# A change to a kernel

A Trainium2 kernel in Tile. Each change is traced through the code before it is run; then its result is given, and at the end why.

## The inputs

The reference program's inputs, by name, type and shape:

~~~text
x: float32 [8, 512, 256]
cond_256: float32 [8, 64]
L0_cond_attn_gamma_w: float32 [256, 64]
L0_cond_attn_beta_w: float32 [256, 64]
L0_cond_W_q: float32 [256, 256]
L0_cond_W_k: float32 [256, 256]
L0_cond_W_v: float32 [256, 256]
L0_cond_W_o: float32 [256, 256]
L0_cond_attn_alpha_w: float32 [256, 64]
L0_cond_ffn_gamma_w: float32 [256, 64]
L0_cond_ffn_beta_w: float32 [256, 64]
L0_cond_gate_w: float32 [1024, 256]
L0_cond_hidden_w: float32 [1024, 256]
L0_cond_out_w: float32 [256, 1024]
L0_cond_out_b: float32 [256]
L0_cond_ffn_alpha_w: float32 [256, 64]
L1_cond_weight: float32 [256]
L1_cond_bias: float32 [256]
L1_cond_lin_w: float32 [256, 64]
L1_cond_lin_b: float32 [256]
~~~

## The kernel

This version passes the check below. Lines that stand in the diff are not repeated here, as marked.

~~~python
from contextlib import ExitStack
import numpy as np
import concourse.bacc as bacc
import concourse.bass as bass
import concourse.tile as tile
from concourse import mybir
from concourse._compat import with_exitstack
from concourse.bass_utils import run_bass_kernel_spmd
from concourse.masks import make_identity
F32 = mybir.dt.float32
F32R = mybir.dt.float32r
I32 = mybir.dt.int32
AF = mybir.ActivationFunctionType
ALU = mybir.AluOpType
AX = mybir.AxisListType
PSUM = bass.MemoryType.PSUM
P = 128
B, L, D = 8, 512, 256
H, DH = 16, 16
DP = 32
VB = 2 * DH + 2
DT = 64
DHID = 4 * D
NC = L // P
NCC = D // P
NF = DHID // P
NCH = 2 * B
L2 = L // 2
HS, KQ = 64, 59
EPS_RMS = 1e-6
EPS_LN = 1e-5
SCALE = 0.25
LEAD = 13
RAMP = 9
T_H = (0, 3, 0, 0, 3)
# ... lines 36 to 47 stand in the diff
    nc = tc.nc
    const = ctx.enter_context(tc.tile_pool(name="const", bufs=1))
    work = ctx.enter_context(tc.tile_pool(name="work", bufs=1))
    small = ctx.enter_context(tc.tile_pool(name="small", bufs=3))
    psum = ctx.enter_context(tc.tile_pool(name="psum", bufs=7, space=PSUM))
    avp = ctx.enter_context(tc.tile_pool(name="avp", bufs=1, space=PSUM))
    dram = ctx.enter_context(tc.tile_pool(name="dram", bufs=1, space=bass.MemoryType.DRAM))
    def bank(name):
        return psum.tile([P, L], F32, tag="bank", name=name)
    def raw_tile(shape, name):
        return work.tile(shape, F32, tag="hT", name=name, bufs=HTB)
    xn_of, x1_of, ob_of = {}, {}, []
    rows_dma, rows_done, pool_mark = [], [], []
    def load(dst, src):
        if pool_mark and not rows_done:
            with tc.issue_after(pool_mark[-1]):
                nc.gpsimd.dma_start(out=dst, in_=src)
        elif rows_dma:
            with tc.issue_after(rows_dma[-1]):
                nc.sync.dma_start(out=dst, in_=src)
        else:
            nc.sync.dma_start(out=dst, in_=src)
    def load_xn(b, half):
        src = a["x"][b].rearrange("(p c) d -> p c d", c=NC)[:, 2 * half : 2 * half + 2]
        if b < 2:
            if half == 0:
                tag, bufs = (("e", EB), ("x1", 2))[b]
                xn_of[b] = work.tile([P, NC, D], F32, tag=tag, name=f"xn{b}", bufs=bufs)
            dst = xn_of[b][:, 2 * half : 2 * half + 2]
        else:
            dst = xn_of[b] = work.tile([P, 2, D], F32, tag="xn", name=f"xn{b}_{half}")
        load(dst, src)
    def load_x1(b):
        x1_of[b] = work.tile([P, NC, D], F32, tag="x1", name=f"x1_{b}", bufs=2)
        load(x1_of[b], a["x"][b].rearrange("(p c) d -> p c d", c=NC))
    for half in range(2):
        load_xn(0, half)
    tT = const.tile([DT + 1, B], F32, name="tT")
    load(tT, a["tT"])
    conda = work.tile([DT + 1, 4 * D], F32, tag="e", name="conda", bufs=EB)
    load(conda, a["condw"][:, : 4 * D])
    wraw = {}
    def load_weight(n):
        wraw[n] = raw_tile([P, NCC, D], f"raw_{n}")
        load(wraw[n], a[n].rearrange("(c p) e -> p c e", p=P))
    for n in ("wq", "wk", "wv"):
        load_weight(n)
    gbT = const.tile([P, 4 * NCC, B], F32, name="gbT")
    NB = 4
    qk2 = [const.tile([P, 2, 2, L], F32R, name=f"qk2_{i}") for i in range(NB)]
    mhalf = const.tile([P, NC], F32, name="mhalf")
    nc.gpsimd.memset(mhalf, -0.5)
    ident = const.tile([P, P], F32, name="ident")
    make_identity(nc, ident)
    def clear_rows(i, engine):
        engine.memset(qk2[i][:, 0].bitcast(F32), 0.0)
        engine.memset(qk2[i][:, 1].bitcast(F32), 1.0)
    clear_rows(0, nc.vector)
    clear_rows(1, nc.gpsimd)
    identr = const.tile([P, P], F32R, name="identr")
    nc.vector.tensor_copy(identr, ident)
    vaug = [const.tile([P, NC * H // 2 * VB + 1], F32, name=f"vaug{i}") for i in range(2)]
    def split(hi, lo, src, hi_engine, lo_engine):
        if hi_engine is nc.scalar:
            nc.scalar.copy(hi, src)
        else:
            hi_engine.tensor_copy(hi, src)
        return lo_engine.tensor_tensor(lo, src, hi.bitcast(F32), ALU.subtract)
    def products(out, pairs):
        n = len(pairs)
        for i, (lh, ll, rh, rl) in enumerate(pairs):
# ... lines 119 to 124 stand in the diff
        if rows_dma:
            pool_mark.append(mark.ins)
        return y
    def squares(ss, src, n, split_squares=False):
        for c in range(n):
            sq = work.tile([P, D], F32, tag="sq", name="sq", bufs=1)
            x, s = src[:, c, :], ss[:, c : c + 1]
            if split_squares and c >= n // 2:
                sq = work.tile([P, D], F32, tag="xs", name="sq")
                nc.vector.scalar_tensor_tensor(sq, x, 1.0, x, ALU.mult, ALU.mult, accum_out=s)
            else:
                nc.scalar.activation(sq, x, AF.Square, accum_out=s)
    def rms_scale(ss, n, tag):
        v = small.tile([P, n], F32, tag=f"ms{tag}", name="ms")
        nc.vector.tensor_scalar(v, ss, 1.0 / D, EPS_RMS, ALU.mult, ALU.add)
        return rsqrt(v, n, tag)
    def normed(dst, src, n, tag, split_squares=False):
        ss = small.tile([P, n], F32, tag=f"ss{tag}", name="ss")
        squares(ss, src, n, split_squares)
        r = rms_scale(ss, n, tag)
        for c in range(n):
            nc.vector.tensor_scalar(dst[:, c, :], src[:, c, :], r[:, c : c + 1], None, ALU.mult)
    def transposed(xs, hi, lo, b, gb0, name, lo_engine):
        ps = bank(f"ps_t{name}").rearrange("p (k l) -> p k l", k=NCC)
        for cc in range(NCC):
            for c in range(2):
                nc.tensor.transpose(
                    ps[:, cc, c * P : (c + 1) * P], xs[:, c, cc * P : (cc + 1) * P], ident
                )
        for cc in range(NCC):
            gamma = gbT[:, gb0 + cc, b : b + 1]
            beta = gbT[:, gb0 + NCC + cc, b : b + 1]
            xf = work.tile([P, L2], F32, tag="xf", name="xf", bufs=3)
            nc.scalar.activation(xf, ps[:, cc], AF.Identity, bias=beta, scale=gamma)
            split(hi[:, cc], lo[:, cc], xf, nc.vector, lo_engine)
    w2p = {}
    def weight_parts(n, hi_engine, lo_engine):
        w2p[n] = tuple(const.tile([P, NCC, D], F32R, name=f"{n}_{i}") for i in "hl")
        return split(*w2p[n], wraw.pop(n), hi_engine, lo_engine)
    def conditions(k):
        ps = bank("ps_gb")
        n = 2 * NCC
        for i in range(k * n, (k + 1) * n):
            nc.tensor.matmul(
                ps[:, (i - k * n) * B : (i - k * n + 1) * B],
                lhsT=conda[:, i * P : (i + 1) * P],
                rhs=tT,
                start=True,
                stop=True,
            )
        nc.scalar.copy(
            gbT[:, k * n : (k + 1) * n].rearrange("p i b -> p (i b)"), ps[:, : n * B]
        )
    xT_of, stage, al_of = {}, {}, {}
    def parts_tile(name):
        return work.tile([P, 2, NCC, L], F32R, tag="T", name=name)
    r_rows = dram.tile([B, L], F32, name="r_rows")
    r_of = {}
    def prep_norm(b):
        if b < 2:
            normed(xn_of[b], xn_of[b], NC, "a", b == 0)
            return
        ss = small.tile([P, NC], F32, tag="ssa", name="ss")
        squares(ss[:, :2], xn_of[b], 2)
        load_xn(b, 1)
        squares(ss[:, 2:], xn_of[b], 2)
        r = rms_scale(ss, NC, "a")
        load(r_rows[b].rearrange("(p c) -> p c", c=NC), r)
        r_of[b] = work.tile([P, L], F32, tag="rb", name=f"rb{b}")
        load(r_of[b], r_rows[b].partition_broadcast(P))
    def prep_transpose(b, half):
        if half == 0:
            xT_of[b] = parts_tile(f"xT{b}")
        t = xT_of[b][:, :, :, half * L2 : (half + 1) * L2]
        if b < 2:
            xs = xn_of[b][:, 2 * half : 2 * half + 2]
            engine = nc.gpsimd if b else nc.vector
            transposed(xs, t[:, 0], t[:, 1], b, 0, f"a{b}_{half}", engine)
            return
        r = r_of[b].rearrange("p (l c) -> p c l", c=NC)[:, 2 * half : 2 * half + 2]
        for cc in range(NCC):
            gamma, beta = gbT[:, cc, b : b + 1], gbT[:, NCC + cc, b : b + 1]
            xf = work.tile([P, L2], F32, tag="xf", name="xf", bufs=3)
            nc.scalar.dma_start(out=xf, in_=a["xT"][b, half, cc])
            x2 = xf.rearrange("p (c l) -> p c l", c=2)
# ... lines 210 to 240 stand in the diff
        dst = qk2[g % NB].rearrange("(r f) i u l -> r f i u l", f=4)
        for u in us:
            rows = slice((2 * gp + u) * 2 * DH, (2 * gp + u + 1) * 2 * DH)
            for f, parts in enumerate((t[:, 1:3], t[:, 1::2], t[:, 0::2])):
                d = nc.sync.dma_start(
# ... lines 246 to 270 stand in the diff
    def unit(i):
        g, r = divmod(i, 8)
        return (g, r // 2, r % 2) if g else (g, r % 4, r // 4)
    nmax, nparts = {}, {}
    def max_unit(i):
        g, qc, u = unit(i)
        if i % 8 == 0:
            nmax[g] = small.tile([P, 2, 2, NC], F32, tag="nm", name=f"nm{i}", bufs=2)
        t = qk2[g % NB]
        for j in range(2):
            ps = bank(f"ps_m{i}_{j}")
            rows = slice(j * HS, j * HS + KQ)
            nc.tensor.matmul(
                ps,
                lhsT=t[rows, 0, u, qc * P : (qc + 1) * P],
                rhs=t[rows, 1, u, :],
                start=True,
                stop=True,
            )
            nc.vector.tensor_reduce(
                nmax[g][:, u, j, qc : qc + 1], ps, AX.X, ALU.max, negate=True
            )
        if i % 8 == 7 and g > 0:
            max_split(g)
    def max_split(g, us=slice(2)):
        if g not in nparts:
            nparts[g] = small.tile([P, 2, 2, 2, NC], F32R, tag="nhl", name=f"nhl{g}", bufs=2)
        t = nparts[g][:, us]
        return split(t[:, :, :, 0], t[:, :, :, 1], nmax[g][:, us], nc.vector, nc.vector)
    def max_rows(g, us=(0, 1)):
        if g >= GD:
            m = small.tile([P, 32], F32, tag="mt", name=f"mt{g}", bufs=2)
            nc.vector.transpose(m, nparts[g].rearrange("p u j t c -> p (u j t c)").bitcast(F32))
            src = dram.tile([8, NC, NC, 32], F32, tag="max", name=f"max{g}", bufs=4)
            nc.sync.dma_start(out=src.rearrange("r c q x -> q (r c) x"), in_=m)
            src = src.rearrange("(u j t) c q x -> j t u (c q x)", u=2, j=2)
            for j in range(2):
                r = j * HS + KQ
                d = nc.sync.dma_start(
                    out=qk2[g % NB][r : r + 5 : 4, 0].bitcast(F32), in_=src[j]
                )
            rows_dma.append(d.ins)
            return
        t = nparts[g][:, us[0] : us[-1] + 1].rearrange("p u j t c -> p (u j t) c")
        n = 4 * len(us)
        ps = bank(f"ps_mt{g}_{us[0]}").bitcast(F32R)[:n]
        for qc in range(NC):
            nc.tensor.transpose(
                ps[:, qc * P : (qc + 1) * P], t[:, :, qc], identr
            )
        m = work.tile([n, L], F32R, tag="mrow", name=f"mrow{g}_{us[0]}")
        nc.scalar.copy(m, ps.bitcast(F32))
        for i in range(2 * len(us)):
            u, j = us[i // 2], i % 2
            r = j * HS + KQ
            d = nc.sync.dma_start(
                out=qk2[g % NB][r : r + 5 : 4, 0, u, :].bitcast(F32),
                in_=m[2 * i : 2 * i + 2].bitcast(F32),
            )
        rows_dma.append(d.ins)
    es = {}
    def score_unit(i):
        g, kc, u = unit(i)
        t = qk2[g % NB]
        e = work.tile([P, 2, L], F32, tag="e", name=f"e{i}", bufs=EB)
        for j in range(2):
            ps = bank(f"ps_s{i}_{j}")
            rows = slice(j * HS, (j + 1) * HS)
            nc.tensor.matmul(
                ps,
                lhsT=t[rows, 1, u, kc * P : (kc + 1) * P],
                rhs=t[rows, 0, u, :],
                start=True,
                stop=True,
            )
            nc.scalar.activation(e[:, j, :], ps, AF.Exp, scale=SCALE)
        es[g, kc, u] = e
    avs, ovs, ods = {}, {}, {}
    def values(g, kc, us=(1, 0)):
        b, i = divmod(g, 4)
        if g not in avs:
            avs[g] = avp.tile([P, L], F32, tag="av", name=f"av{g}")
        for u in us:
            e = es.pop((g, kc, u))
            for j in (1, 0):
                h = 2 * u + j
                v = (kc * H // 2 + 2 * i + u) * VB + 3 * j
                nc.tensor.matmul(
                    avs[g][h * DP : (h + 1) * DP, :],
                    lhsT=vaug[b % 2][:, v : v + DP],
                    rhs=e[:, j, :],
                    start=(kc == 0),
                    stop=(kc == NC - 1),
                )
        if kc < NC - 1 or 1 not in us:
            return
        sb = work.tile([P, L], F32, tag="avsb", name=f"avsb{g}")
        nc.scalar.copy(sb, avs.pop(g))
        c, gp = divmod(i, 2)
# ... lines 370 to 433 stand in the diff
        nc.gpsimd.tensor_tensor(w2, rows[:, 0, :], rows[:, 0, :], ALU.mult)
# ... lines 435 to 443 stand in the diff
    def load_wgh(f):
        raw = raw_tile([P, 2, NCC, P], f"rawg{f}")
        load(raw, a["wgh"][f])
        split(wgh[0][:, f], wgh[1][:, f], raw, nc.scalar, nc.gpsimd)
    def load_wout(f):
        raw = raw_tile([P, 2, D], f"rawo{f}")
        load(raw, a["wout"][f : f + 2].rearrange("f p d -> p f d"))
        split(wout[0][:, f : f + 2], wout[1][:, f : f + 2], raw, nc.scalar, nc.gpsimd)
    alf, shf, abf, xs_of, fT, hTs, accs = {}, {}, {}, {}, {}, {}, {}
    cond_rows = dram.tile([B, 4 * D], F32, name="cond_rows")
    def load_condw():
        w = work.tile([DT + 1, 3 * D], F32, tag="x1", name="condw", bufs=2)
        load(w, a["condw"][:, 4 * D :])
        return w
    def condition_rows():
        al = work.tile([B, D], F32, tag="ala", name="rows_a")
        fr = work.tile([B, 3, D], F32, tag="fr", name="rows_f", bufs=2)
        for i, (dst, f) in enumerate(
            ((al, AF.Copy), (fr[:, 0, :], AF.Copy), (fr[:, 1, :], AF.Tanh))
        ):
            ps = bank(f"ps_c{i}")[:B, :D]
            nc.tensor.matmul(
                ps, lhsT=tT, rhs=w[:, i * D : (i + 1) * D], start=True, stop=True
            )
            nc.scalar.activation(dst, ps, f)
        sh = fr[:, 1, :]
        nc.gpsimd.tensor_tensor(sh, sh, rows[:B, 1, :], ALU.add)
        nc.gpsimd.tensor_tensor(sh, sh, rows[:B, 0, :], ALU.mult)
        nc.gpsimd.tensor_tensor(sh, sh, rows[:B, 1, :], ALU.add)
        nc.gpsimd.tensor_tensor(fr[:, 2, :], fr[:, 0, :], ob_of.pop(), ALU.mult)
        load(cond_rows[:, :D], al)
        load(cond_rows[:, D:], fr.rearrange("p i d -> p (i d)"))
    def ffn_rows(b):
        t = work.tile([P, 3, D], F32, tag="fr", name=f"fr{b}", bufs=2)
# ... lines 478 to 545 stand in the diff
            nc.vector.bn_stats(st[:, i, :], x2[:, i, :])
            nc.vector.bn_aggr(mv[:, i, :], st[:, i, :])
# ... lines 548 to 600 stand in the diff
        at(T_W + 2 * f, load_wgh, f)
# ... lines 602 to 608 stand in the diff
        nc.gpsimd.memset(t, 1.0)
    conditions(0)
    weight_parts("wk", nc.scalar, nc.gpsimd)
    last = weight_parts("wv", nc.scalar, nc.gpsimd)
    with tc.issue_after(last.ins):
        for i in (2, 3):
            clear_rows(i, nc.gpsimd)
# ... lines 616 to 633 stand in the diff
                    max_unit(i)
            else:
                max_unit(i)
            if i % 4 == 3:
                split0 = max_split(0, slice(i // 4, i // 4 + 1))
        for half in range(2):
# ... lines 640 to 658 stand in the diff
            if i % 2 == 1 and 11 <= i <= nu + 1:
# ... lines 660 to 665 stand in the diff
    l1 = {k[len("L1_cond_") :]: v for k, v in g.items() if k.startswith("L1_cond_")}
    tT = np.ones((DT + 1, B), np.float32)
    tT[:DT] = g["cond_256"].T
    condw = np.zeros((DT + 1, 7 * D), np.float32)
    names = ("attn_gamma_w", "attn_beta_w", "ffn_gamma_w", "ffn_beta_w", "attn_alpha_w", "ffn_alpha_w")
    for i, w in enumerate([l0[n] for n in names] + [l1["lin_w"]]):
        condw[:DT, i * D : (i + 1) * D] = w.T
# ... lines 673 to 682 stand in the diff
        "xT": xT,
        "tT": tT,
        "condw": condw,
        "wq": l0["W_q"].T,
# ... lines 687 to 693 stand in the diff
        "weight": l1["weight"],
# ... lines 695 to 701 stand in the diff
    }
    out = nc.dram_tensor("out", (B, L, D), F32, kind="ExternalOutput").ap()
    with tile.TileContext(nc, schedule_with_timeline_sim=True) as tc:
        block_kernel(tc, aps, out)
    r = run_bass_kernel_spmd(nc, [arrays], core_ids=[0])
    return r.results[0]["out"]
~~~

## The check

Each version is built for the chip and then run in the instruction-level simulator with its race detector on. The run must end, and the outputs must be finite and agree with the reference within bounds. A version can fail by a data race, a semaphore race, a deadlock, NaN or inf, wrong values, a read of memory that it has not written, or a refusal by the build. The simulator fills memory that was never written with NaN and refuses most reads of bytes that still belong to an earlier tile. Tile gives a tile its slot at its first write; tiles of one tag take their slots in the order in which the code first writes them, while other ready work may be reordered; a deadlock over slots is found when the kernel is built. The race detector takes semaphore waits and drains, with what follows from them, as order. Queue order serves between TensorE's matmuls and transposes, except in the row-tile case below; on another engine it does not order a compute instruction's write after an earlier compute instruction's read, whatever the distance. It also counts as data races, when nothing orders them, two engines on one PSUM bank and 32-partition quadrant, reads included; two matmuls from different row tiles of one tiling mode into one bank and quadrant; and two Pool instructions in which different Q7 cores both read or both write the same 16 partitions, the cores being counted from each operand's start partition. A wait on an engine's compute instruction covers its earlier compute instructions. Most reads of SBUF or PSUM bytes last written under another tensor's name are refused, padding included.

## Change 1, to the kernel above

~~~diff
--- before.py
+++ after.py
@@ -36,12 +36,15 @@
 HTB = 4
 EB = 5
 T_W = 7
-PREP = {1: (4, (8, 9), (14, 14, 23, 24), (10, 15), (14, 19, 28, 34)), 2: (-1, (12, 12), (15, 15, 22, 22), (14, 18), (16, 18, 30, 33)), 3: (-5, (11, 11), (14, 14, 24, 26), (19, 16), (15, 20, 31, 36))}
-OUT = {0: (4, 6, (7, 7), (10, 10)), 1: (3, 5, (6, 6), (9, 10))}
-FFN = {0: (22, (10, 10), (6, 8), (5, 4)), 1: (19, (10, 13), (5, 10), (7, 5)), 2: (23, (7, 8), (4, 5), (8, 5)), 3: (21, (5, 9), (4, 5), (7, 7))}
+PREP = {1: (4, (8, 9), (14, 24), 10, (14, 19, 28, 34)), 2: (-5, (11, 11), (14, 23), 18, (16, 20, 31, 36))}
+T_DEN = 3
+T_AO = 8
+T_FFN = 12
+FILL = 1450.0
 T_MR = 4
 T_MR0 = 5
 GD = 8
+AFTER = mybir.DependencyInfo(mybir.DependencyClass.Sync, mybir.DependencyReason.DATA)
 ORDERED = {mybir.EngineType.PE}
 @with_exitstack
 def block_kernel(ctx: ExitStack, tc: tile.TileContext, a: dict, out: bass.AP):
@@ -119,6 +122,39 @@
             nc.tensor.matmul(out, lhsT=lh, rhs=rh, start=(i == 0), stop=False)
             nc.tensor.matmul(out, lhsT=lh, rhs=rl, start=False, stop=False)
             nc.tensor.matmul(out, lhsT=ll, rhs=rh, start=False, stop=(i == n - 1))
+    def dual(banks, items):
+        n = len(items[0])
+        ends = []
+        def half(k, i, phase, r):
+            out, lhsT, rhs = items[k][i]
+            rows = slice(r * HS, (r + 1) * HS)
+            return nc.tensor.matmul(
+                out,
+                lhsT=lhsT[rows],
+                rhs=rhs[rows],
+                start=(phase == i == 0),
+                stop=(phase == 1 and i == n - 1),
+            )
+        for phase in range(2):
+            if phase:
+                yield None
+            for i in range(n):
+                def step(i=i, phase=phase):
+                    if phase and i == 0:
+                        tc.add_manual_dep(nc.tensor.nop().ins, ends[0].ins.name, AFTER, reason="banks")
+                    half(phase, i, phase, 0)
+                    mm = half(1 - phase, i, phase, 1)
+                    if phase == 0 and i == n - 1:
+                        ends.append(mm)
+                yield step, items[0][i][2]
+    def full(banks, items):
+        for its in items:
+            for i, (out, lhsT, rhs) in enumerate(its):
+                def step(i=i, out=out, lhsT=lhsT, rhs=rhs, n=len(its)):
+                    nc.tensor.matmul(out, lhsT=lhsT, rhs=rhs, start=(i == 0), stop=(i == n - 1))
+                yield step, rhs
+    def three(out, lh, ll, rh, rl):
+        return [(out, lh, rh), (out, lh, rl), (out, ll, rh)]
     def rsqrt(v, n, tag):
         y = small.tile([P, n], F32, tag=f"y{tag}", name=f"y{tag}")
         mark = nc.gpsimd.tensor_tensor(y, v, mhalf[:, :n], ALU.pow)
@@ -210,31 +246,22 @@
             nc.vector.scalar_tensor_tensor(x2, x2, gamma, r, ALU.mult, ALU.mult)
             hi, lo = t[:, 0, cc], t[:, 1, cc]
             nc.scalar.activation(xf, xf, AF.Identity, bias=beta)
-            split(hi, lo, xf, nc.vector, nc.gpsimd)
-    qk_ps = {}
-    def prep_qk(n, i, l0=0, l1=L):
+            split(hi, lo, xf, nc.scalar, nc.gpsimd)
+    def prep_qk(n, mode):
         b, c = divmod(n, 2)
         x = xT_of[b]
-        wh, wl = w2p[("wq", "wk")[i]]
-        if l0 == 0:
-            qk_ps[n, i] = bank(f"ps_qk{n}_{i}")
-        ps = qk_ps[n, i][:, l0:l1]
-        products(
-            ps,
-            [
-                (
-                    wh[:, cc, c * P : (c + 1) * P],
-                    wl[:, cc, c * P : (c + 1) * P],
-                    x[:, 0, cc, l0:l1],
-                    x[:, 1, cc, l0:l1],
-                )
-                for cc in range(NCC)
-            ],
-        )
-        if i == 0 and l0 == 0:
-            stage[n] = work.tile([P, 4, L], F32R, tag="qks", name=f"qks{n}")
-        t = stage[n][:, :, l0:l1]
-        split(t[:, 1 + i], t[:, 3 * i], ps, nc.scalar, nc.vector)
+        ps = [bank(f"ps_qk{n}_{i}") for i in range(2)]
+        col = slice(c * P, (c + 1) * P)
+        items = []
+        for i in range(2):
+            wh, wl = w2p[("wq", "wk")[i]]
+            items.append([])
+            for cc in range(NCC):
+                items[i] += three(ps[i], wh[:, cc, col], wl[:, cc, col], x[:, 0, cc], x[:, 1, cc])
+        yield from mode(ps, items)
+        t = stage[n] = work.tile([P, 4, L], F32R, tag="qks", name=f"qks{n}")
+        for i in range(2):
+            split(t[:, 1 + i], t[:, 3 * i], ps[i], nc.scalar, nc.vector)
     def qk_rows(g, us=(0, 1)):
         n, gp = divmod(g, 2)
         t = stage[n]
@@ -246,25 +273,30 @@
                     out=dst[:, f, :, u, :].bitcast(F32), in_=parts[rows].bitcast(F32)
                 )
         rows_dma.append(d.ins)
-    def prep_v(b, half):
-        x = xT_of[b]
-        wh, wl = w2p["wv"]
-        ps = bank(f"ps_v{b}_{half}").rearrange("p (c d) -> p c d", d=D)
-        for i in range(2):
-            c = slice((2 * half + i) * P, (2 * half + i + 1) * P)
-            products(
-                ps[:, i, :],
-                [
-                    (x[:, 0, cc, c], x[:, 1, cc, c], wh[:, cc, :], wl[:, cc, :])
-                    for cc in range(NCC)
-                ],
-            )
+    def token_products(ps, x, w):
+        return [
+            [
+                item
+                for i in range(2)
+                for cc in range(NCC)
+                for c in (slice((2 * k + i) * P, (2 * k + i + 1) * P),)
+                for item in three(
+                    ps[k].rearrange("p (c d) -> p c d", d=D)[:, i],
+                    x[:, 0, cc, c], x[:, 1, cc, c], w[0][:, cc], w[1][:, cc],
+                )
+            ]
+            for k in range(2)
+        ]
+    def prep_v(b, mode):
+        ps = [bank(f"ps_v{b}_{k}") for k in range(2)]
+        yield from mode(ps, token_products(ps, xT_of[b], w2p["wv"]))
         n = NC * H // 2
         dst = vaug[b % 2][:, : n * VB].rearrange("p (g e) -> p g e", e=VB)
-        dst = dst[:, half * n // 2 : (half + 1) * n // 2]
-        src = ps.rearrange("p c (h j d) -> p (c h) j d", j=2, d=DH)
-        for j in range(2):
-            nc.scalar.copy(dst[:, :, 3 * j : 3 * j + 2 * DH - 1 : 2], src[:, :, j])
+        for k in range(2):
+            half = dst[:, k * n // 2 : (k + 1) * n // 2]
+            src = ps[k].rearrange("p (g j d) -> p g j d", j=2, d=DH)
+            for j in range(2):
+                nc.scalar.copy(half[:, :, 3 * j : 3 * j + 2 * DH - 1 : 2], src[:, :, j])
     def load_alpha(b):
         al_of[b] = work.tile([P, D], F32, tag="ala", name=f"ala{b}")
         load(al_of[b], cond_rows[b, :D].partition_broadcast(P))
@@ -370,64 +402,52 @@
         if gp == 0:
             ovs[b, c] = work.tile([P, L], F32, tag="ov", name=f"ov{b}_{c}", bufs=2)
         if i == 0:
-            ods[b] = work.tile([H, L], F32, tag="od", name=f"od{b}")
+            ods[b] = small.tile([P, 64], F32, tag="od", name=f"od{b}", bufs=2)
         nc.sync.dma_start(out=ovs[b, c][gp * HS : (gp + 1) * HS, :], in_=sb[0::2, :])
         for j in range(2):
-            r = 4 * i + j
             first = (1, DP + 29)[j]
-            nc.sync.dma_start(out=ods[b][r : r + 3 : 2, :], in_=sb[first :: 2 * DP, :])
-    rhl, rrow, o_of = {}, {}, {}
+            for u in range(2):
+                r = (4 * i + 2 * u + j) * 8
+                nc.sync.dma_start(
+                    out=ods[b][r : r + 8, :],
+                    in_=sb[first + 2 * DP * u : first + 2 * DP * u + 1, :].rearrange("a (k l) -> a k l", k=8),
+                )
+    o_of, den_of = {}, {}
+    den_rows = dram.tile([B, H, L], F32, name="den_rows")
     def denominators(b):
-        od = ods.pop(b)
-        ps = bank(f"ps_d{b}")[:, : NC * H]
-        for c in range(NC):
-            nc.tensor.transpose(
-                ps[:, c * H : (c + 1) * H], od[:, c * P : (c + 1) * P], ident[:H, :H]
-            )
-        r = small.tile([P, NC, H], F32, tag="rec", name="rec", bufs=1)
-        nc.vector.reciprocal(r, ps.rearrange("p (c h) -> p c h", h=H))
-        t = small.tile([P, NC, 2, H], F32R, tag="rhl", name="rhl", bufs=1)
-        split(t[:, :, 0], t[:, :, 1], r, nc.vector, nc.vector)
-        rhl[b] = t
-    def denominator_rows(b):
-        t = rhl.pop(b)
-        ps = bank(f"ps_dr{b}").bitcast(F32R)[: 2 * H]
-        for c in range(NC):
-            nc.tensor.transpose(
-                ps[:, c * P : (c + 1) * P], t[:, c].rearrange("p t h -> p (t h)"), identr
-            )
-        rrow[b] = work.tile([2 * H, L], F32R, tag="rrow", name=f"rrow{b}")
-        nc.scalar.copy(rrow[b], ps.bitcast(F32))
+        r = small.tile([P, 64], F32, tag="rec", name="rec", bufs=2)
+        nc.vector.reciprocal(r, ods.pop(b))
+        nc.sync.dma_start(out=den_rows[b].rearrange("h (k l) -> (h k) l", l=64), in_=r)
+        for c in range(2):
+            t = den_of[b, c] = work.tile([P, L], F32, tag="den", name=f"den{b}_{c}", bufs=2)
+            src = den_rows[b, c * 8 : (c + 1) * 8].unsqueeze(1).broadcast_to([8, DH, L])
+            nc.sync.dma_start(out=t, in_=src)
     def normalized(b, c):
         if c == 0:
             o_of[b] = parts_tile(f"o{b}")
         ov = ovs.pop((b, c))
-        ps = bank(f"ps_n{b}_{c}")
-        nc.tensor.matmul(ps, lhsT=selr[:, c, :], rhs=rrow[b], start=True, stop=True)
-        nc.vector.tensor_tensor(ov, ov, ps, ALU.mult)
+        nc.vector.tensor_tensor(ov, ov, den_of.pop((b, c)), ALU.mult)
         split(o_of[b][:, 0, c], o_of[b][:, 1, c], ov, nc.scalar, nc.gpsimd)
-    def attention_out(b, half):
-        o = o_of[b]
-        wh, wl = w2p["wo"]
-        ps = bank(f"ps_ao{b}_{half}").rearrange("p (c d) -> p c d", d=D)
-        for i in range(2):
-            c = slice((2 * half + i) * P, (2 * half + i + 1) * P)
-            products(
-                ps[:, i, :],
-                [(o[:, 0, k, c], o[:, 1, k, c], wh[:, k, :], wl[:, k, :]) for k in range(NCC)],
-            )
-        t = work.tile([P, 2, D], F32, tag="t", name=f"ao{b}_{half}", bufs=2)
-        nc.vector.tensor_tensor(
-            t, ps, al_of[b].unsqueeze(1).broadcast_to([P, 2, D]), ALU.mult
-        )
-        two = x1_of[b][:, 2 * half : 2 * half + 2, :]
-        engine = nc.vector if b == B - 1 else nc.gpsimd
-        engine.tensor_tensor(two, t, two, ALU.add)
-    rows = const.tile([P, 2, D], F32, name="rows")
+    def attention_out(b, mode):
+        ps = [bank(f"ps_ao{b}_{k}") for k in range(2)]
+        yield from mode(ps, token_products(ps, o_of[b], w2p["wo"]))
+        for k in range(2):
+            t = work.tile([P, 2, D], F32, tag="t", name=f"ao{b}_{k}", bufs=2)
+            nc.vector.tensor_tensor(
+                t,
+                ps[k].rearrange("p (c d) -> p c d", d=D),
+                al_of[b].unsqueeze(1).broadcast_to([P, 2, D]),
+                ALU.mult,
+            )
+            two = x1_of[b][:, 2 * k : 2 * k + 2, :]
+            engine = nc.vector if b == B - 1 else nc.gpsimd
+            engine.tensor_tensor(two, t, two, ALU.add)
+        for k in range(2):
+            ffn_norm(b, k)
+    rows = work.tile([P, 2, D], F32, tag="xs", name="rows")
     w2 = const.tile([P, D], F32, name="w2")
     wgh = [const.tile([P, NF, 2, NCC, P], F32R, name=f"wgh_{i}") for i in "hl"]
     wout = [const.tile([P, NF, D], F32R, name=f"wout_{i}") for i in "hl"]
-    selr = const.tile([2 * H, 2, P], F32R, name="selr")
     def load_rows():
         for i, n in enumerate(("weight", "bias")):
             load(rows[:, i, :], a[n].partition_broadcast(P))
@@ -435,9 +455,6 @@
         ob = work.tile([B, D], F32, tag="t", name="ob", bufs=2)
         load(ob, a["out_b"].partition_broadcast(B))
         ob_of.append(ob)
-        sel = raw_tile([2 * H, 2, P], "sel")
-        load(sel, a["sel"])
-        nc.gpsimd.tensor_copy(selr, sel)
     def load_wo():
         load_weight("wo")
         weight_parts("wo", nc.scalar, nc.gpsimd)
@@ -478,68 +495,94 @@
         load(t.rearrange("p i d -> p (i d)"), cond_rows[b, D:].partition_broadcast(P))
         alf[b], shf[b], abf[b] = t[:, 0], t[:, 1], t[:, 2]
     def ffn_norm(b, half):
-        xs = work.tile([P, 2, D], F32, tag="xs", name=f"xs{b}_{half}")
-        normed(xs, x1_of[b][:, 2 * half : 2 * half + 2], 2, "f")
-        xs_of[b, half] = xs
+        if half == 0:
+            xs_of[b] = work.tile([P, NC, D], F32, tag="xs", name=f"xs{b}")
         two = x1_of[b][:, 2 * half : 2 * half + 2, :]
+        ss = small.tile([P, 2], F32, tag="ssf", name="ss")
+        squares(ss, two, 2)
+        r = rms_scale(ss, 2, "f")
+        for c in range(2):
+            nc.scalar.activation(
+                xs_of[b][:, 2 * half + c], two[:, c], AF.Copy, scale=r[:, c : c + 1]
+            )
         nc.gpsimd.tensor_tensor(
             two, two, abf[b].unsqueeze(1).broadcast_to([P, 2, D]), ALU.add
         )
-    def ffn_transpose(b, half):
-        t = work.tile([P, 2, NCC, L2], F32R, tag="fT", name=f"fT{b}_{half}", bufs=2)
-        transposed(xs_of.pop((b, half)), t[:, 0], t[:, 1], b, 2 * NCC, f"f{b}_{half}", nc.gpsimd)
-        fT[b, half] = t
-    def hidden(b, half, f):
-        x = fT[b, half]
-        ps = bank(f"ps_h{b}_{half}_{f}").rearrange("p (i l) -> p i l", i=2)
-        for i in range(2):
-            products(
-                ps[:, i],
-                [
-                    (wgh[0][:, f, i, cc], wgh[1][:, f, i, cc], x[:, 0, cc], x[:, 1, cc])
-                    for cc in range(NCC)
-                ],
-            )
-        h = work.tile([P, L2], F32, tag="h", name=f"h{b}_{half}_{f}", bufs=2)
-        nc.scalar.activation(h, ps[:, 0], AF.Tanh, scale=0.5)
-        nc.vector.scalar_tensor_tensor(h, h, 1.0, ps[:, 0], ALU.add, ALU.mult)
-        nc.vector.scalar_tensor_tensor(h, h, 0.5, ps[:, 1], ALU.mult, ALU.mult)
-        t = work.tile([P, 2, L2], F32R, tag="hT", name=f"hT{b}_{half}_{f}", bufs=HTB)
-        split(t[:, 0], t[:, 1], h, nc.scalar, nc.gpsimd)
-        hTs[b, half, f] = t
-    def ffn_out(b, half, f):
-        last = (b, half) == (B - 1, 1)
-        if f == 0:
-            if last:
-                accs[b, half] = [bank(f"ps_y{b}_{half}_{c}")[:, :D].unsqueeze(1) for c in range(2)]
-            else:
-                t = bank(f"ps_y{b}_{half}").rearrange("p (c d) -> p c d", d=D)
-                accs[b, half] = [t[:, c : c + 1] for c in range(2)] + [t]
-        ps, t = accs[b, half], hTs.pop((b, half, f))
-        for c in range(2):
-            for i, j in ((0, 0), (0, 1), (1, 0)):
-                nc.tensor.matmul(
-                    ps[c][:, 0],
-                    lhsT=t[:, i, c * P : (c + 1) * P],
-                    rhs=wout[j][:, f, :],
-                    start=(f == 0 and (c == 0 or last) and i == j == 0),
-                    stop=(f == NF - 1 and (c == 1 or last) and i == 1),
+    def ffn_transpose(b, mode):
+        xs = xs_of.pop(b)
+        ps = [bank(f"ps_t{b}_{k}").rearrange("p (i c l) -> p i c l", i=NCC, l=HS) for k in range(2)]
+        for cc in range(NCC):
+            for c in range(NC):
+                def step(cc=cc, c=c):
+                    for k in range(2):
+                        rows = slice(k * HS, (k + 1) * HS)
+                        nc.tensor.transpose(
+                            ps[k][:, cc, c],
+                            xs[rows, c, cc * P : (cc + 1) * P],
+                            ident[rows, rows],
+                        )
+                yield step, ident
+        t = fT[b] = work.tile([P, 2, NCC, L], F32R, tag="fT", name=f"fT{b}")
+        for cc in range(NCC):
+            gamma = gbT[:, 2 * NCC + cc, b : b + 1]
+            beta = gbT[:, 3 * NCC + cc, b : b + 1]
+            xf = work.tile([P, L], F32, tag="xf", name="xf", bufs=3)
+            xf4 = xf.rearrange("p (c k l) -> p k c l", c=NC, k=2)
+            for k in range(2):
+                nc.scalar.activation(xf4[:, k], ps[k][:, cc], AF.Identity, bias=beta, scale=gamma)
+            split(t[:, 0, cc], t[:, 1, cc], xf, nc.vector, nc.gpsimd)
+    def hidden(b, half, fp, mode):
+        x = fT[b]
+        cols = slice(half * L2, (half + 1) * L2)
+        ps = [bank(f"ps_h{b}_{half}_{fp}_{i}") for i in range(2)]
+        items = [
+            [
+                item
+                for k in range(2)
+                for cc in range(NCC)
+                for item in three(
+                    ps[i][:, k * L2 : (k + 1) * L2],
+                    wgh[0][:, 2 * fp + k, i, cc], wgh[1][:, 2 * fp + k, i, cc],
+                    x[:, 0, cc, cols], x[:, 1, cc, cols],
                 )
-        if f < NF - 1:
-            return
-        if last:
+            ]
+            for i in range(2)
+        ]
+        yield from mode(ps, items)
+        h = work.tile([P, L], F32, tag="h", name=f"h{b}_{half}_{fp}", bufs=2)
+        nc.scalar.activation(h, ps[0], AF.Tanh, scale=0.5)
+        nc.vector.scalar_tensor_tensor(h, h, 1.0, ps[0], ALU.add, ALU.mult)
+        nc.vector.scalar_tensor_tensor(h, h, 0.5, ps[1], ALU.mult, ALU.mult)
+        t = work.tile([P, 2, 2, L2], F32R, tag="hT", name=f"hT{b}_{half}_{fp}", bufs=HTB)
+        flat = t.rearrange("p i k l -> p i (k l)")
+        split(flat[:, 0], flat[:, 1], h, nc.scalar, nc.gpsimd)
+        hTs[b, half, fp] = t
+    def ffn_out(b, half, mode):
+        ps = [bank(f"ps_y{b}_{half}_{c}")[:, :D] for c in range(2)]
+        ts = [hTs.pop((b, half, fp)) for fp in range(NF // 2)]
+        items = [
+            [
+                (ps[c], ts[f // 2][:, i, f % 2, c * P : (c + 1) * P], wout[j][:, f])
+                for f in range(NF)
+                for i, j in ((0, 0), (0, 1), (1, 0))
+            ]
+            for c in range(2)
+        ]
+        if mode is full:
             for c in range(2):
-                finish(b, 2 * half + c, ps[c])
+                yield from mode(ps[c : c + 1], items[c : c + 1])
+                finish(b, 2 * half + c, ps[c : c + 1])
         else:
-            finish(b, 2 * half, ps[2])
+            yield from mode(ps, items)
+            finish(b, 2 * half, ps)
     def finish(b, c0, ps):
-        n = ps.shape[1]
+        n = len(ps)
         x2 = x1_of[b][:, c0 : c0 + n, :]
         t = work.tile([P, 2, D], F32, tag="t", name=f"t{b}_{c0}", bufs=2)[:, :n]
-        nc.vector.tensor_tensor(
-            t, ps, alf[b].unsqueeze(1).broadcast_to([P, n, D]), ALU.mult
-        )
-        nc.vector.tensor_tensor(x2, t, x2, ALU.add)
+        for i in range(n):
+            nc.vector.tensor_tensor(t[:, i], ps[i], alf[b], ALU.mult)
+        engine = nc.vector if n == 1 else nc.gpsimd
+        engine.tensor_tensor(x2, t, x2, ALU.add)
         st = small.tile([P, n, 6], F32, tag="st", name="st")
         mv = small.tile([P, n, 2], F32, tag="mv", name="mv")
         for i in range(n):
@@ -548,53 +591,57 @@
         v = small.tile([P, n], F32, tag="v", name="v")
         nc.vector.tensor_scalar(v, mv[:, :, 1], EPS_LN, None, ALU.add)
         r = rsqrt(v, n, "l")
-        for i in range(n):
-            xi = x2[:, i, :]
-            nc.vector.scalar_tensor_tensor(xi, xi, mv[:, i, 0:1], w2, ALU.subtract, ALU.mult)
-        for i in range(n):
-            xi = x2[:, i, :]
-            nc.vector.scalar_tensor_tensor(xi, xi, r[:, i : i + 1], shf[b], ALU.mult, ALU.add)
+        if n == 1:
+            nc.vector.scalar_tensor_tensor(x2[:, 0], x2[:, 0], mv[:, 0, 0:1], w2, ALU.subtract, ALU.mult)
+            nc.vector.scalar_tensor_tensor(x2[:, 0], x2[:, 0], r, shf[b], ALU.mult, ALU.add)
+        else:
+            m = small.tile([P, n], F32, tag="m", name="m")
+            nc.vector.scalar_tensor_tensor(m, mv[:, :, 0], -1.0, r, ALU.mult, ALU.mult)
+            for i in range(n):
+                nc.scalar.activation(
+                    x2[:, i], x2[:, i], AF.Identity, bias=m[:, i : i + 1], scale=r[:, i : i + 1]
+                )
+            for op, row in ((ALU.mult, w2), (ALU.add, shf[b])):
+                engine.tensor_tensor(x2, x2, row.unsqueeze(1).broadcast_to([P, n, D]), op)
         nc.sync.dma_start(
             out=out[b].rearrange("(p c) d -> p c d", c=NC)[:, c0 : c0 + n, :], in_=x2
         )
-    plan = {}
+    plan, jobs, due, rowed = {}, [], [], {0, 1}
     def at(t, f, *args):
         plan.setdefault(t, []).append((f, args))
+    def job(t, f, *args):
+        jobs.append((t, len(jobs), f, args))
     UB = 32
+    nu = UB * B
     for b in range(B):
         t = UB * (b - 1)
         if b > 0:
             if b > 1:
-                at(t - 12, load_xn, b, 0)
-            norm, tr, qk, v, r = PREP[min(b, 3)]
+                at(t + PREP[2][0] - 7, load_xn, b, 0)
+            norm, tr, qk, v, r = PREP[min(b, 2)]
             at(t + norm, prep_norm, b)
             for half in range(2):
                 at(t + tr[half], prep_transpose, b, half)
-                at(t + qk[half], prep_qk, 2 * b, half)
-                at(t + v[half], prep_v, b, half)
-                at(t + qk[2 + half], prep_qk, 2 * b + 1, half)
+                job(t + qk[half], prep_qk, 2 * b + half)
+            job(t + v, prep_v, b)
             for i in range(4):
-                at(t + r[i], qk_rows, 4 * b + i)
+                at(t + r[i], due.append, 4 * b + i)
         if b == 1:
             at(t + UB + 18, rows_done.append, True)
         at(t + UB + 18, load_x1, b)
         at(t + UB + 30, load_alpha, b)
+        at(t + UB + 26, ffn_rows, b)
         t = UB * (b + 1)
-        d, dr, n, o = OUT[min(b, 1)]
-        at(t + d, denominators, b)
-        at(t + dr, denominator_rows, b)
+        at(t + T_DEN, denominators, b)
         for half in range(2):
-            at(t + n[half], normalized, b, half)
-            at(t + o[half], attention_out, b, half)
-        t_f, fn, ft, y = FFN[min(b, 1) if b < B - 2 else b - B + 4]
-        at(t + t_f - fn[0] - 4, ffn_rows, b)
+            at(t + T_DEN + 3, normalized, b, half)
+        job(t + T_AO, attention_out, b)
+        job(t + T_FFN, ffn_transpose, b)
         for half in range(2):
-            t0 = t + t_f + 16 * half
-            at(t0 - fn[half], ffn_norm, b, half)
-            at(t0 - ft[half], ffn_transpose, b, half)
-            for f in range(NF):
-                at(t0 + 2 * f, hidden, b, half, f)
-                at(t0 + 2 * f + y[half], ffn_out, b, half, f)
+            for fp in range(NF // 2):
+                job(t + T_FFN + 2 + 12 * half + 2 * fp, hidden, b, half, fp)
+            job(t + T_FFN + 10 + 12 * half, ffn_out, b, half)
+    jobs.sort(key=lambda j: j[:2])
     at(T_W - 4, load_rows)
     at(T_W - 2, load_wo)
     for f in range(NF):
@@ -602,7 +649,6 @@
         if f % 2 == 0:
             at(T_W + 1 + 2 * f, load_wout, f)
     at(24, condition_rows)
-    nu = UB * B
     prep_norm(0)
     weight_parts("wq", nc.vector, nc.gpsimd)
     for t in vaug:
@@ -616,18 +662,19 @@
     with tc.manual_schedule(engines=ORDERED):
         for half in range(2):
             prep_transpose(0, half)
-        for half in range(2):
-            for i in range(2):
-                prep_qk(0, i, half * L2, (half + 1) * L2)
+        def run(gen):
+            for step in gen:
+                if step is not None:
+                    step[0]()
+        run(prep_qk(0, full))
         conditions(1)
         qk_rows(0, (0,))
         qk_rows(0, (1,))
         qk_rows(1)
-        prep_v(0, 0)
-        prep_v(0, 1)
+        run(prep_v(0, full))
         for i in range(8):
             if i == 6:
-                prep_qk(1, 0)
+                run(prep_qk(1, full))
                 max_rows(0, (0,))
             if i >= 4:
                 with tc.issue_after(split0.ins):
@@ -640,19 +687,43 @@
             load_xn(1, half)
         w = load_condw()
         m = 8
-        at(T_H[0], max_rows, 0, (1,))
-        at(T_H[2], prep_qk, 1, 1)
-        at(T_H[3], qk_rows, 2)
-        at(T_H[4], qk_rows, 3)
-        for i in range(max(plan) + 1):
+        at(0, max_rows, 0, (1,))
+        at(0, due.append, 2)
+        at(3, due.append, 3)
+        fill = {"gen": None, "credit": 0.0, "others": 0, "free": 0}
+        def filler(i, credit):
+            fill["credit"] = min(fill["credit"] + credit, 2 * FILL)
+            while fill["credit"] > 0:
+                if fill["others"] < fill["free"]:
+                    assert i < nu + 2, i
+                    return
+                if fill["gen"] is None:
+                    if not jobs or jobs[0][0] > i:
+                        return
+                    _, _, f, args = jobs.pop(0)
+                    fill["gen"] = f(*args, dual if i < nu - 6 else full)
+                step = next(fill["gen"], False)
+                if step is False:
+                    fill["gen"] = None
+                elif step is None:
+                    fill["free"] = fill["others"] + 2
+                else:
+                    step[0]()
+                    fill["credit"] -= step[1].free_size() / 2.4 * 1.1
+        for i in range(max(max(plan), nu + 8) + 1):
             if i < nu:
                 score_unit(i)
+                fill["others"] += 1
+            filler(i, FILL / 2)
+            if i < nu:
                 for _ in range(2):
-                    if m < min(nu, i + min(LEAD, RAMP + i // 2) + 1):
+                    if m < min(nu, i + min(LEAD, RAMP + i // 2) + 1) and m // 8 in rowed:
                         max_unit(m)
                         m += 1
+                        fill["others"] += 1
                 if i % 8 == (T_MR if i > 8 else T_MR0) and i < nu - 8:
                     max_rows(i // 8 + 1)
+            filler(i, FILL / 2)
             if 1 <= i <= 8:
                 g, kc, u = unit(i - 1)
                 values(g, kc, (u,))
@@ -660,6 +731,12 @@
                 values(*unit(i - 3)[:2])
             for f, args in plan.get(i, ()):
                 f(*args)
+            while due and due[0] // 2 in stage:
+                rowed.add(due[0])
+                qk_rows(due.pop(0))
+        for i in range(nu + 9, nu + 3 * UB):
+            filler(i, 1e9)
+        assert not jobs and fill["gen"] is None
 def kernel(**inputs):
     g = {k: np.asarray(v) for k, v in inputs.items()}
     l0 = {k[len("L0_cond_") :]: v for k, v in g.items() if k.startswith("L0_cond_")}
@@ -673,10 +750,6 @@
     condw[DT, 6 * D :] = l1["lin_b"]
     def hidden_blocks(w):
         return w.reshape(NF, P, NCC, P).transpose(0, 3, 2, 1)
-    sel = np.zeros((2, H, 2, 8, DH), np.float32)
-    for h in range(H):
-        sel[:, h, h // 8, h % 8] = 1.0
-    sel = sel.reshape(2 * H, 2, P)
     xT = g["x"].reshape(B, P, 2, 2, NCC, P).transpose(0, 2, 4, 5, 3, 1).reshape(B, 2, NCC, P, L2)
     arrays = {
         "x": g["x"],
@@ -687,7 +760,6 @@
         "wk": l0["W_k"].T,
         "wv": l0["W_v"].T,
         "wo": l0["W_o"].T,
-        "sel": sel,
         "wgh": np.stack([hidden_blocks(l0["gate_w"]), hidden_blocks(l0["hidden_w"])], axis=2),
         "wout": l0["out_w"].T.reshape(NF, P, D),
         "out_b": l0["out_b"],
@@ -695,7 +767,7 @@
         "bias": l1["bias"],
     }
     arrays = {k: np.ascontiguousarray(v) for k, v in arrays.items()}
-    nc = bacc.Bacc("TRN2", target_bir_lowering=False, num_devices=1)
+    nc = bacc.Bacc("TRN2", target_bir_lowering=False, num_devices=1, dynamic_dma_scratch_size=4096)
     aps = {
         k: nc.dram_tensor(k, v.shape, mybir.dt.from_np(v.dtype), kind="ExternalInput").ap()
         for k, v in arrays.items()
~~~

### Trace

1. The hunks, in order.
- Constants: two-entry `PREP`, `T_DEN`, `T_AO`, `T_FFN`, `FILL`; `AFTER` is a Sync data dependency.
- New generators `dual`, `full`; new helper `three`. `dual` splits each contraction into rows 0:64 and 64:128 across two tag "bank" tiles, with a PE `nop` at the phase change.
- `prep_transpose` split moves to ScalarE. `prep_qk` takes two banks and writes "qks" after both.
- `token_products`, `prep_v`: two banks, each with two column groups of 256.
- `ods` becomes [128, 64] in `small`; `den_rows` in DRAM; tag "den" bufs=2; `attention_out` uses `token_products` and calls `ffn_norm`; `rows` moves to tag "xs".
- `sel` load removed.
- `ffn_norm` ("xs" [P,4,256]), `ffn_transpose` (row-tiled transposes, "xf" [P,512], "fT" bufs 1), `hidden`, `ffn_out`, `finish` reworked.
- `finish` tail, `jobs`, `due`, `rowed`.
- `nu` moved; prologue uses `run(..., full)`; main loop gets `filler`.
- Host: `sel` dropped, `dynamic_dma_scratch_size=4096`.

2. When `dual` first runs. Jobs sorted by time for b=1 (t=0): `prep_v` at 10, `prep_qk` n=2 at 14, n=3 at 24. `filler` passes `dual if i < nu - 6`, with nu=256, so `prep_v(1, dual)` starts at i=10. `prep_transpose(1, ·)` is planned at 8 and 9, so `xT_of[1]` exists by then.

3. Bank use in `dual`, n=12 for `prep_v`. Phase 0, each i: `half(0,i,0,0)` writes bank 0 from rows 0:64, then `half(1,i,0,1)` writes bank 1 from rows 64:128. Phase 1: `half(1,i,1,0)` writes bank 1 from rows 0:64, then `half(0,i,1,1)` writes bank 0 from rows 64:128. Within a phase the row tiles keep to separate banks. Across the phase change each bank is written on all four quadrants by the other row tile. The Trainium skill, PSUM — Partial Sum Buffer, states that different row tiles may not access one bank together and that software must synchronise them. The check counts such a pair as a race and denies queue order across row tiles. So the pair needs a semaphore wait or a drain.

4. What orders the phases? `yield None` sets `fill["free"] = fill["others"] + 2`, which lets two other units be issued in between. That is distance in the queue, not a wait on `ends[0]`. The only candidate is:
`tc.add_manual_dep(nc.tensor.nop().ins, ends[0].ins.name, AFTER, reason="banks")`.
The signature is `(from_inst, to_inst.name, ...)`, an edge from the first argument to the second. Read that way, `ends[0]` (the last phase-0 matmul, traced earlier) depends on the nop, which is traced later. PE is in `ORDERED` under `manual_schedule`, so the matmul would wait on an instruction queued behind it, which is a cycle. If the nop is hoisted instead, it orders nothing between phases, and the step 3 pair is unordered.
Read the other way, the nop waits for `ends[0]` to complete. A wait on the last phase-0 matmul covers the earlier ones, and the phase-1 matmuls follow the nop on the PE queue, so the pair is closed. The direction is not fixed by the printed code. The nop also has no data edge to the phase-1 matmuls; only `ORDERED` keeps it ahead of them.

5. Incidental order. A score or max matmul in the gap waits on ScalarE or VectorE for a free bank. Those engines read banks of earlier units, issued before or among the phase-0 steps. With 7 slots and two held by `dual`, five rotate. The four banks taken in the gap reuse slots freed by readers of matmuls issued before `ends[0]`, since five slots exceed four allocations. No such wait implies completion of `ends[0]`. Ordering therefore rests on the nop alone.

6. Entry and exit of a `dual` job. A fresh bank's first write waits on the release of the earlier tile, whose readers followed its matmuls. Readers after phase 1 depend on both writers. Both ends are semaphore-ordered.

7. Accumulation bits. `start=(phase == i == 0)`: only i=0 of phase 0 starts, once per bank. In `prep_v`, items 0..5 write columns 0:256 and items 6..11 write 256:512. Item 0 clears the bits of the whole bank over all quadrants (M=128). Item 6 finds clear bits and overwrites; 7..11 and all of phase 1 add. This is the idiom of one start per bank with disjoint columns. Each bank receives rows 0:64 and 64:128 of every product once. `full` uses `start=(i == 0)` per bank, with the same result. `hidden` columns k·256 behave alike.

8. `ffn_transpose`. `ps[k]` is [P, 2, 4, 64]; row tile k writes only bank k, in fp32, with `ident[rows, rows]` starting at the same partition as `xs[rows]`. `xf4` maps column c·128 + k·64 + l, which is partition k·64+l of chunk c, matching the earlier layout. Both halves of `xf` are written before `split`.

9. Denominators. Head h = 4i+2u+j, r = 8h, runs 0..120, so `ods[b][r:r+8]` covers all 128 partitions over i=0..3. The old rows were 4i+j and 4i+j+2 from partitions `first` and `first+64`; the new code keeps that. The source view `a (k l) -> a k l` stays inside one partition. `den_rows[b]` as (h k) l restores [H, L]. `den_of[b,c]` takes heads 8c..8c+7, each over 16 partitions, matching `ovs`. Last `values` for batch 0 is g=3, kc=3, unit 30 or 31, issued by i=33; `denominators(0)` is at 35. Two "den" tiles, two slots, consumed at 38.

10. Slot counts. "hT" has 4 slots; `ffn_out` needs four `hidden` results and jobs run serially, so four are live and freed before the next half's splits. Weight raws end at 7+14=21, before `hidden` at 46. `rows` in "xs" (bufs 1) is written at 3 and read through `condition_rows` at 24; the "sq" tile of that tag is written in `prep_norm(0)` earlier; `xs0` comes after 40. No cycle there. `abf[b]` is loaded at t+58 of the previous window, before `attention_out`. "fr" bufs=2: `fr0` at 26, `fr1` at 58, `fr2` at 90 needs `fr0` released by `finish(0)`, planned at 54 and 66. That holds unless the filler lags by over 20 units.

11. `max_rows(i//8+1)` needs `nparts`, and `max_unit` is now gated on `rowed`. g=2 is due at i=0 with `stage[1]` present; g=4 is due at 14 but waits for `stage[2]`, after `prep_v(1)` and `prep_qk(2)`. Each job costs about 24×(256 or 512)/2.4×1.1 ≈ 2800 to 5600 credit, at 1450 per unit, so it finishes near i=19; `max_rows(4)` is at i=28. Eight units at two per step fit.

12. Space. "xs" +2 KiB, "xf" +3, "h" +2, "den" +4, `rows` −2, "od" and "rrow" about −3; "fT" and "hT": hT rises from 2 to 4 KiB ×4, +8. The scratch setting returns 12 KiB. The full total is not formed here.

13. Weighing. Values, coverage and slots close. The open point is the phase change in `dual`, first met at `prep_v(1)`. The argument order names the nop as the source of the edge, so the phase-1 matmuls are not shown to wait on `ends[0]`. A cycle under the ordered PE queue is possible; an unordered pair of row tiles on one bank and quadrant is the more direct result. Forecast: a data race on PSUM, with deadlock second and a pass if the nop is the waiter.

Verdict before the run: it fails with a data race (chance of passing: 36 in 100).

### Result

The version passed the check. It also gave the right result on a Trainium2 chip.

## Why change 1 passed

A near version failed with a data race:

~~~text
PsumBankConflict: PSUM bank conflict (core 0): PE WRITE(ps_v1_1_638) and the earlier PE WRITE(ps_v1_1_638) both use PSUM bank 6, partitions 0-31, and nothing orders them: the earlier instruction is PE instruction #191 and engine PE is only synchronized with PE instructions through #167. PSUM collision: two Tensor Engine matmuls from different row tiles (stationary operands at SBUF partitions 64 and 0, tiling mode 64x128) write the same PSUM bank quadrant (partitions 0-127 and 0-127) without ordering. The PE array runs different row tiles of one tiling mode concurrently; on trn2 this is NRT error 1004 (PSUM_COLLISION) at 4 or more fp32 columns per matmul and silently wrong sums at 1-2 columns [cut]
~~~

From that version to this one:

~~~diff
--- before.py
+++ after.py
@@ -141,14 +141,10 @@
             for i in range(n):
                 def step(i=i, phase=phase):
-                    if i < n - 1:
-                        first = half(phase, i, phase, 0)
-                        half(1 - phase, i, phase, 1)
-                    else:
-                        half(1 - phase, i, phase, 1)
-                        ends.append(half(phase, i, phase, 0))
                     if phase and i == 0:
-                        tc.add_manual_dep(
-                            first.ins, ends[0].ins.name, AFTER, reason="halves of the rows share a bank"
-                        )
+                        tc.add_manual_dep(nc.tensor.nop().ins, ends[0].ins.name, AFTER, reason="banks")
+                    half(phase, i, phase, 0)
+                    mm = half(1 - phase, i, phase, 1)
+                    if phase == 0 and i == n - 1:
+                        ends.append(mm)
                 yield step, items[0][i][2]
     def full(banks, items):
~~~

The weakest place is the phase change in `dual`. `ps_v1_1` is written from rows 64:128 in phase 0 and from rows 0:64 in phase 1. The deciding rule is in the message and in the Trainium skill, PSUM — Partial Sum Buffer, which agree: two row tiles of one tiling mode on one bank and quadrant need explicit ordering.

The line that supplies it is `tc.add_manual_dep(nc.tensor.nop().ins, ends[0].ins.name, AFTER, reason="banks")`. The first argument is the waiter. The nop waits for `ends[0]`, the last phase-0 matmul, and the phase-1 matmuls follow it on the `ORDERED` PE queue. The Trainium skill, TensorE: Matmul & The Clock Gate, states that matmuls finish in program order, so this wait covers all 24 matmuls of phase 0. The PSUM page's warning concerns an increment on a nop; this nop carries the wait.

The near version hung the edge on `first.ins`, a rows 0:64 matmul, towards a rows 0:64 matmul. Its message shows PE synchronized only through #167, short of #191, with stationary partitions 64 and 0. That pair is likely a phase-0 write of `ps_v1_1` and a phase-1 write. The edge gave no covering wait, likely because it was left to queue order; the message does not say why. The near edge moved to the other row tile's matmul without a nop: not run.

The trace in hindsight. Step 4 reached the deciding line and gave the right reading as its second option, then wrote "The direction is not fixed by the printed code". Step 13 chose the wrong one: "The argument order names the nop as the source of the edge, so the phase-1 matmuls are not shown to wait on `ends[0]`". It assumed that an edge's source is the producer.

`tc.issue_after(ins)` draws its edges from the later instructions to `ins`, and the kernel uses it that way in `with tc.issue_after(last.ins)`. The source is therefore the waiter. The call also creates the nop after `ends[0]` exists and calls the dependency `AFTER`. The cycle named as second fault is absent for the same reason.

Step 11 miscounted: `prep_qk` has 12 steps of 512, about 2816 credit, not 5600. Step 12 understated the savings: "od" and "rrow" were 2 KiB each, and `selr` (1 KiB) was left out. Neither slip changes the verdict.

To carry over. When a change makes two row tiles of one tiling mode write one PSUM bank in turn, find the instruction that waits for the first tile's last matmul and check that it stands ahead of the second tile's matmuls. For a manual dependency, settle which argument is the waiter before forecasting.
